# A change to a kernel

A Trainium2 kernel in raw Bass. Each change is traced through the code before it is run; then its result is given, and at the end why.

## The inputs

From the reference program:

~~~python
kernel_name = 'mk_gnn_ffn_d1_gnn_r8_512a59'
~~~

The reference program's inputs, by name, type and shape:

~~~text
x: float32 [3750, 256]
src: int32 [123750]
dst: int32 [123750]
edge_type_8: int32 [123750]
L0_gnn_conv_weights: float32 [8, 4, 256, 64]
L0_gnn_attn_l: float32 [8, 4, 64]
L0_gnn_attn_r: float32 [8, 4, 64]
L0_gnn_h_bias: float32 [256]
L0_ffn_W_gat: float32 [256, 16]
L0_ffn_att_src: float32 [4, 4]
L0_ffn_att_dst: float32 [4, 4]
L0_ffn_b_gat: float32 [16]
L0_ffn_ln_gamma: float32 [16]
L0_ffn_ln_beta: float32 [16]
L0_ffn_W1: float32 [4, 256, 512]
L0_ffn_b1: float32 [4, 512]
L0_ffn_W2: float32 [4, 512, 256]
L0_ffn_b2: float32 [4, 256]
L0_ffn_edge_index: int32 [2, 131072]
~~~

## The kernel

This version passes the check below. Parts that the changes do not touch are left out, as marked.

~~~python
from contextlib import ExitStack, contextmanager
import concourse.bass as bass
from concourse import mybir
F32, BF16, I32, U16 = mybir.dt.float32, mybir.dt.bfloat16, mybir.dt.int32, mybir.dt.uint16
ALU = mybir.AluOpType
ACT = mybir.ActivationFunctionType
AX = mybir.AxisListType.X
P = 128
N = 3750
NB = -(-N // P)
NBP = 32
D = 256
KC = D // P
H = 4
R = 8
# ... lines 16 to 18 left out
X = 4
FF = 2 * D
U = 8
G2 = 2 * U
EPS = 1e-5
SLOPE = 0.2
BIG = 1.0e30
# ... lines 26 to 31 left out
        self.slots = -(-(self.raw + NB) // G2) * G2
        self.tiles = -(-self.slots // P)
        self.lane = self.tiles * P
        self.rels = types
        self.er = types * H
        self.row = row
        self.feats = feats
        self.out = feats + H
REL = Graph("rel", -(-E1 // P), R, H, D)
ROUTE = Graph("route", E2 // P + NB, 1, X * H + H, X * H)
def row_bcast(ap, parts=P):
    return bass.AP(ap.tensor, ap.offset, [[0, parts]] + [list(x) for x in ap.ap])
class Chain:
    def __init__(self, eng, sem, step=None, per_step=0, before=0):
        self.eng, self.sem, self.step, self.per_step, self.before, self.n = eng, sem, step, per_step, before, 0
    def link(self, ins):
        ins.then_inc(self.sem, 1)
        self.n += 1
        at = self.before + self.n
        self.eng.wait_ge(self.sem, at if self.step is None else self.step * self.per_step + at)
    def end(self):
        assert self.step is None or self.n == self.per_step, (self.n, self.per_step)
@contextmanager
def stage(nc, name=""):
    sems = []
    with ExitStack() as ctx:
        def sb(label, shape, dt=F32):
            return ctx.enter_context(nc.sbuf_tensor(name + label, shape, dt))
        def ps(label, shape, dt=F32):
            return ctx.enter_context(nc.psum_tensor(name + label, shape, dt))
        def sem(label):
            sems.append(nc.alloc_semaphore(name + label))
            return sems[-1]
        yield sb, ps, sem
# ... lines 66 to 68 left out
def each_step(eng, steps, body):
    body(0)
    with eng.Fori(1, steps) as i:
        body(i)
def wait_before_reuse(eng, sem, step, per_step, at=0):
    if not (isinstance(step, int) and step == 0):
# ... lines 75 to 80 stand in the diff
    with stage(nc) as (_, _, sem):
        filled = sem("const_filled")
        made = sem("const_made")
        with nc.Block() as block:
            @block.gpsimd
            def _(pool):
                nc.gpsimd.memset(C.ident[:, :], 0.0).then_inc(filled, 1)
                nc.gpsimd.memset(C.before[:, :], 1.0).then_inc(filled, 1)
# ... lines 89 to 95 stand in the diff
                                        base=0, pattern=[[-1, P]], channel_multiplier=1).then_inc(made, 1)
                nc.gpsimd.affine_select(out=C.after[:, :], in_=C.after[:, :], compare_op=ALU.is_gt, fill=0.0,
# ... lines 98 to 102 left out
            def _(dve):
                dve.wait_ge(made, 5)
                nc.vector.tensor_copy(C.count[:, :], C.count_i[:, :]).then_inc(filled, 1)
                nc.vector.tensor_copy(C.part[:, :], C.part_i[:, :]).then_inc(filled, 1)
def prepare_edges(nc, C, g, S, src_in, dst_in, type_in):
    T = g.raw_tiles
    W = T * P
    with stage(nc, g.name + "_") as (sb, ps, sem):
# ... lines 111 to 118 left out
        rows = sb("pe_rows", [P, T, 2, P], U16)
# ... lines 120 to 122 left out
        filled = sem("pe_filled")
# ... lines 124 to 128 left out
        chain = sem("pe_chain")
# ... lines 130 to 202 left out
def onehot(nc, C, out, values, width):
    return nc.vector.tensor_tensor(out, bc(values, [1, U], [0, width]), bc(C.count[:, 0:1], [0, U], [1, width]),
                                   ALU.is_equal)
def count_edges(nc, C, g, S):
    steps = g.raw // G2
    with stage(nc, g.name + "_") as (sb, ps, sem):
        low = [sb(f"ce_low{h}", [P, U, P], BF16) for h in range(2)]
        blk = [sb(f"ce_blk{h}", [P, U, NBP], BF16) for h in range(2)]
        size = sb("ce_size", [P, NBP])
        size_i = sb("ce_size_i", [P, NBP], I32)
        ends = sb("ce_ends", [P, NBP])
        zeros = sb("ce_zeros", [P, NBP])
        starts = sb("ce_starts", [P, NBP])
        chunk_i = sb("ce_chunk_i", [P, g.tiles], I32)
# ... lines 217 to 223 stand in the diff
        one = sem("ce_onehot_ready")
        used = [sem(f"ce_onehot_used{h}") for h in range(2)]
        cleared = sem("ce_cleared")
# ... lines 227 to 229 left out
        chain = sem("ce_chain")
        stored = sem("ce_stored")
        numbered = sem("ce_numbered")
        numbers_ready = sem("ce_numbers_ready")
        with nc.Block() as block:
            @block.gpsimd
            def _(pool):
                nc.gpsimd.memset(free[:, :], (FREE_LO + 256 * FREE_HI) << 15).then_inc(numbered, 1)
                nc.gpsimd.iota(chunk_i[:, :], [[P * P, g.tiles]], base=0, channel_multiplier=P).then_inc(numbered, 1)
            @block.sync
            def _(sp):
# ... lines 241 to 250 stand in the diff
                def step(i):
                    for h in range(2):
                        wait_before_reuse(dve, used[h], i, 1)
                        at = i * G2 + h * U
                        onehot(nc, C, low[h][:, :, :], S.lo[:, bass.ds(at, 1)], P)
                        onehot(nc, C, blk[h][:, :, :], S.hi[:, bass.ds(at, 1)], NBP).then_inc(one, 1)
# ... lines 257 to 269 left out
                ch.link(nc.vector.scalar_tensor_tensor(size[:, :], S.start[:, :], -1.0, S.counts[:, :], ALU.add,
                                                       ALU.add))
                ch.link(nc.vector.tensor_scalar(S.last[:, :], size[:, :], 0.0, None, ALU.max))
                dve.wait_ge(numbered, 2)
                ch.link(nc.vector.tensor_copy(chunk_f[:, :], chunk_i[:, :]))
# ... lines 275 to 282 stand in the diff
                def step(i):
                    for h in range(2):
                        pe.wait_ge(one, i * 2 + h + 1)
                        for u in range(U):
                            last = nc.tensor.matmul(counts_ps[:, 0:NBP], low[h][:, u, :], blk[h][:, u, :],
                                                    start=False, stop=False)
                        last.then_inc(used[h], 1)
# ... lines 290 to 292 left out
                pe.wait_ge(chain, 1)
# ... lines 294 to 296 left out
def scatter_edges(nc, C, g, S):
    steps = g.raw // G2
    with stage(nc, g.name + "_") as (sb, ps, sem):
        low = [sb(f"se_low{h}", [P, U, P], BF16) for h in range(2)]
        blk = [sb(f"se_blk{h}", [P, U, NBP], BF16) for h in range(2)]
        low_t = [sb(f"se_low_t{h}", [P, U, P]) for h in range(2)]
        rows = [sb(f"se_rows{h}", [P, U, 2, P], U16) for h in range(2)]
# ... lines 304 to 311 left out
        look = [ps(f"se_look{h}", [P, 512]) for h in range(2)]
        rows_in = [sem(f"se_rows_in{h}") for h in range(2)]
# ... lines 314 to 316 left out
        looked = sem("se_looked")
        picked = sem("se_picked")
        matched = sem("se_matched")
        slots = sem("se_slots_ready")
        chain = sem("se_chain")
        begun = sem("se_scatter_begun")
        sent = [sem(f"se_sent{h}") for h in range(2)]
        with nc.Block() as block:
            @block.sync
            def _(sp):
                def load_rows(i, h):
                    wait_before_reuse(sp, matched, i, 2, h - 1)
                    chunk = S.key_rows[bass.ds(i * G2 + h * U, U), :, :]
                    sp.dma_start(rows[h][:, :, :, :].rearrange("p u k e -> p (u k e)"),
                                 row_bcast(chunk.rearrange("u k e -> (u k e)"))).then_inc(rows_in[h], 16)
                def step(i):
                    load_rows(i, 0)
                    load_rows(i, 1)
# ... lines 335 to 338 left out
            def _(dve):
                ch0 = Chain(dve, chain)
                ch0.link(nc.vector.tensor_copy(table[0][:, 0, :], S.start[:, :]))
                def onehots(i, h):
# ... lines 343 to 345 left out
                    dve.wait_ge(rows_in[h], i * 16 + 16)
                    nc.vector.tensor_scalar(low_t[h][:, :, :], rows[h][:, :, 1, :], C.part[:, 0:1], None,
                                            ALU.is_equal).then_inc(one, 1)
                def matches(i, h):
                    for u in range(U):
                        ins = nc.vector.scalar_tensor_tensor(
# ... lines 352 to 359 stand in the diff
                        onehots(*ahead(i, h))
                        dve.wait_ge(grown, i * 2 + h + 1)
                        ch.link(nc.vector.tensor_tensor(
                            table[h][:, 1:, :], grow[h][:, 0:U * NBP].rearrange("p (u b) -> p u b", b=NBP),
                            bc(table[h][:, 0, 0:1], [0, U], [1, NBP]), ALU.add))
                        nc.vector.tensor_copy(table[1 - h][:, 0, :], table[h][:, U, :]).then_inc(tables, 1)
                        matches(*ahead(i, h))
                        dve.wait_ge(looked, i * 2 + h + 1)
# ... lines 368 to 415 left out
def read_slots(nc, C, g, S):
    T = g.tiles
    W = T * P
    with stage(nc, g.name + "_") as (sb, ps, sem):
# ... lines 420 to 429 left out
        chain = sem("rs_chain")
        split = sem("rs_split")
        stored = sem("rs_stored")
# ... lines 433 to 437 left out
            def _(sp):
                sp.dma_start(packed[:, :].rearrange("p (t e) -> p t e", e=P),
                             S.sorted.rearrange("(t p e) o -> p t (e o)", p=P, e=P)).then_inc(loaded, 16)
                sp.wait_ge(split, 1)
                sp.dma_start(S.low_rows.rearrange("(t p) e -> p t e", p=P), low_u[:, :, :]).then_inc(stored, 16)
                sp.wait_ge(stored, 16)
# ... lines 444 to 470 left out
def score_edges(nc, C, g, S):
    steps = g.slots // G2
    with stage(nc, g.name + "_") as (sb, ps, sem):
        index = [sb(f"sc_index{h}", [P, U], I32) for h in range(2)]
        got = [sb(f"sc_got{h}", [P, U, g.row]) for h in range(2)]
        rows = [sb(f"sc_rows{h}", [P, U, P], U16) for h in range(2)]
        low_t = [sb(f"sc_low_t{h}", [P, U, P]) for h in range(2)]
        type1 = [sb(f"sc_type{h}", [P, U, R]) for h in range(2)]
        pick = [sb(f"sc_pick{h}", [P, U, g.rels, H]) for h in range(2)]
        dest = [sb(f"sc_dest{h}", [P, U, H]) for h in range(2)]
        both = [sb(f"sc_sum{h}", [P, U, H]) for h in range(2)]
        score = [sb(f"sc_score{h}", [P, U * H]) for h in range(2)]
        turned = [sb(f"sc_turned{h}", [U * H, P]) for h in range(2)]
        look = [ps(f"sc_look{h}", [P, 512]) for h in range(2)]
        turn = [ps(f"sc_turn{h}", [P, 512]) for h in range(2)]
# ... lines 486 to 492 stand in the diff
        chain = sem("sc_chain")
        scored = sem("sc_scored")
        turn_done = sem("sc_turn_done")
        kept = sem("sc_kept")
        turn_copied = sem("sc_turn_copied")
        stored = [sem(f"sc_stored{h}") for h in range(2)]
# ... lines 499 to 519 stand in the diff
                            nc.gpsimd.indirect_dma_start(
                                got[h][:, u, :], None, S.score_table,
                                bass.IndirectOffsetOnAxis(ap=index[h][:, u:u + 1], axis=0)).then_inc(gathered[h], 16)
# ... lines 523 to 537 stand in the diff
                            ch.link(nc.vector.tensor_tensor(
                                pick[h][:, :, :, :], found.rearrange("p (u r h) -> p u r h", r=R, h=H),
                                bc(type1[h][:, 0, 0:1], [R, U], [1, R], [0, H]), ALU.mult))
# ... lines 541 to 545 left out
                        dve.wait_ge(gathered[h], (i * 16 + 16) * U)
# ... lines 547 to 554 stand in the diff
                            score[h][:, :], both[h][:, :, :].rearrange("p u h -> p (u h)"), SLOPE,
# ... lines 556 to 576 stand in the diff
                def step(i):
                    for h in range(2):
                        at = i * G2 + h * U
                        act.wait_ge(scored, i * 2 + h + 1)
                        nc.scalar.copy(S.score[:, bass.ds(at * H, U * H)], score[h][:, :]).then_inc(kept, 1)
                        act.wait_ge(turn_done, i * 2 + h + 1)
                        wait_before_reuse(act, stored[h], i, 16)
                        nc.scalar.copy(turned[h][:, :], turn[h][0:U * H, 0:P]).then_inc(turn_copied, 1)
# ... lines 585 to 590 left out
def node_maxima(nc, C, g, S):
    T, L = g.tiles, g.lane
    full, part = divmod(g.slots, T)
    with stage(nc, g.name + "_") as (sb, ps, sem):
# ... lines 595 to 597 left out
        score = sb("nm_score", [P, H, L])
        peak = sb("nm_peak", [P, L, H])
# ... lines 600 to 604 left out
        index = sb("nm_index", [P, NBP], I32)
        across = [ps(f"nm_across{i}", [P, 512]) for i in range(2)]
        cleared = sem("nm_cleared")
        loaded = sem("nm_loaded")
        chain = sem("nm_chain")
# ... lines 610 to 612 left out
        stored = sem("nm_stored")
        gathered = sem("nm_gathered")
        with nc.Block() as block:
# ... lines 616 to 639 left out
            def _(dve):
# ... lines 641 to 666 left out
                ins.then_inc(peaks, 1)
            @block.tensor
            def _(pe):
                pe.wait_ge(diag_ready, 1)
                nc.tensor.matmul(across[0][:, :], C.ones[:, :], diag[:, 0:H, :].rearrange("p h q -> p (h q)"),
                                 start=True, stop=True)
                nc.tensor.matmul(across[1][:, 0:P], C.ones[:, :], diag[:, H, :], start=True,
# ... lines 674 to 681 stand in the diff
        rows = [sb(f"su_rows{h}", [P, U, P], U16) for h in range(2)]
        low_t = [sb(f"su_low_t{h}", [P, U, P]) for h in range(2)]
        low = [sb(f"su_low{h}", [P, U, P]) for h in range(2)]
# ... lines 685 to 789 stand in the diff
                    for h in range(2):
# ... lines 791 to 797 stand in the diff
        mean = sb(f"{name}_mean", [P, NB])
        var = sb(f"{name}_var", [P, NB])
        std = sb(f"{name}_std", [P, NB])
        chain = sem(f"{name}_chain")
# ... lines 802 to 819 left out
            def _(act):
                act.wait_ge(var_ready, 1)
                nc.scalar.activation(std[:, :], var[:, :], ACT.Sqrt).then_inc(std_ready, 1)
def load_nodes(nc, S, x_in):
    last = N - (NB - 1) * P
    with stage(nc) as (_, _, sem):
        cleared = sem("ln_cleared")
# ... lines 827 to 829 left out
            def _(pool):
                nc.gpsimd.memset(S.x[:, NB - 1, :], 0.0).then_inc(cleared, 1)
            @block.sync
            def _(sp):
                sp.dma_start(S.x[:, 0:NB - 1, :],
                             x_in[0:(NB - 1) * P, :].rearrange("(t p) d -> p t d", p=P)).then_inc(loaded, 16)
                sp.wait_ge(cleared, 1)
                sp.dma_start(S.x[0:last, NB - 1, :], x_in[(NB - 1) * P:N, :]).then_inc(loaded, 16)
                sp.wait_ge(loaded, 32)
# ... lines 839 to 847 left out
        feats = [sb(f"rf_feats{h}", [P, R * D]) for h in range(2)]
        parts = [sb(f"rf_parts{h}", [P, RH]) for h in range(2)]
        turn = ps("rf_turn", [P, 512])
        banks = [ps(f"rf_bank{q}", [P, 512]) for q in range(4)]
        part = ps("rf_part", [P, 512])
        loaded = sem("rf_loaded")
        chain = sem("rf_chain")
# ... lines 855 to 863 left out
        stored = [sem(f"rf_stored{h}") for h in range(2)]
# ... lines 865 to 888 left out
            def _(pool):
                def step(i):
                    for h in range(2):
                        wait_before_reuse(pool, turn_done, i, 2, h - 1)
                        nc.gpsimd.tensor_copy(tile[h][:, :], S.normed[:, bass.ds(i * 2 + h, 1), :].rearrange(
                            "p t d -> p (t d)")).then_inc(tile_ready, 1)
                each_step(pool, NB // 2, step)
# ... lines 896 to 960 left out
        chain = sem("aa_chain")
        with nc.Block() as block:
            @block.sync
            def _(sp):
                sp.dma_start(bias[:, :], row_bcast(bias_in)).then_inc(loaded, 16)
# ... lines 966 to 977 left out
def routing_features(nc, C, S, w_in, src_in, dst_in):
    XH = X * H
    WIDTH = XH + 2 * H
# ... lines 981 to 986 left out
        feats = [sb(f"gf_feats{h}", [P, XH + H]) for h in range(2)]
# ... lines 988 to 990 left out
        chain = sem("gf_chain")
# ... lines 992 to 997 left out
        kept = sem("gf_kept")
        stored = [sem(f"gf_stored{h}") for h in range(2)]
# ... lines 1000 to 1005 left out
                def step(i):
                    for h in range(2):
                        sp.wait_ge(copied, i * 2 + h + 1)
                        sp.dma_start(S.score_table[bass.ds((i * 2 + h) * P, P), :], feats[h][:, :]).then_inc(stored[h], 16)
# ... lines 1010 to 1013 left out
            def _(pool):
                def step(i):
                    for h in range(2):
                        wait_before_reuse(pool, turn_done, i, 2, h - 1)
                        nc.gpsimd.tensor_copy(tile[h][:, :], S.normed[:, bass.ds(i * 2 + h, 1), :].rearrange(
                            "p t d -> p (t d)")).then_inc(tile_ready, 1)
                each_step(pool, NB // 2, step)
# ... lines 1021 to 1039 left out
            def _(act):
                def step(i):
                    for h in range(2):
                        act.wait_ge(turn_done, i * 2 + h + 1)
                        nc.scalar.copy(turned[h][:, :, :].rearrange("p k n -> p (k n)"),
                                       turn[h][:, 0:KC * P]).then_inc(turn_copied, 1)
                each_step(act, NB // 2, step)
# ... lines 1047 to 1064 left out
def route(nc, C, S, bias_in, gamma_in, beta_in):
    XH = X * H
    with stage(nc) as (sb, ps, sem):
        rows = sb("ro_rows", [P, 3, XH])
# ... lines 1069 to 1074 left out
        score = sb("ro_score", [P, NB, X])
# ... lines 1076 to 1081 left out
        chain = sem("ro_chain")
# ... lines 1083 to 1088 left out
            def _(sp):
                for s, a in enumerate((bias_in, gamma_in, beta_in)):
                    sp.dma_start(rows[:, s, :], row_bcast(a)).then_inc(loaded, 16)
            @block.scalar
            def _(act):
                act.wait_ge(var_ready, 1)
                nc.scalar.activation(std[:, :], var[:, :], ACT.Sqrt).then_inc(std_ready, 1)
                act.wait_ge(shifted, 1)
                nc.scalar.activation(power[:, :, :].rearrange("p b x -> p (b x)"),
                                     score[:, :, :].rearrange("p b x -> p (b x)"), ACT.Exp).then_inc(powered, 1)
# ... lines 1099 to 1143 left out
GT = 3
def experts(nc, C, S, w1_in, b1_in, w2_in, b2_in, out):
    FT = FF // P
    XF = X * FT
    GN = GT * P
    groups = NB // GT
    last = N - (NB - 1) * P
    with stage(nc) as (sb, ps, sem):
# ... lines 1152 to 1156 left out
        tiles = sb("ex_tiles", [P, GT, D])
# ... lines 1158 to 1171 left out
        added = sem("ex_added")
        stored = sem("ex_stored")
        with nc.Block() as block:
# ... lines 1175 to 1188 left out
            def _(pool):
                def step(i):
                    wait_before_reuse(pool, turn_done, i, KC)
                    nc.gpsimd.tensor_copy(tiles[:, :, :], S.normed[:, bass.ds(i * GT, GT), :]).then_inc(tiles_ready, 1)
                each_step(pool, groups, step)
# ... lines 1194 to 1242 left out
            def _(dve):
                def step(i):
                    for n in range(GT * X):
# ... lines 1246 to 1251 left out
                        nc.vector.scalar_tensor_tensor(row, down[n % 4][:, 0:D], gate, row, ALU.mult,
                                                       ALU.add).then_inc(added, 1)
# ... lines 1254 to 1256 left out
def graph_space(nc, g):
    S = Space()
    def dram(name, shape, dt=F32):
        return nc.dram_tensor(f"{g.name}_{name}", shape, dt, kind="Internal").ap()
# ... lines 1261 to 1267 stand in the diff
    S.peak_table = dram("peak_table", [g.tiles * P * P, H])
    return S
def attend(nc, C, g, S, src, dst, typ, features, finish):
    with stage(nc, g.name + "_") as (sb, _, _):
# ... lines 1272 to 1278 stand in the diff
            W = g.raw_tiles * P
            S.lo, S.hi, S.key = (sb(f"{name}", [P, W]) for name in ("lo", "hi", "key"))
            S.packed = sb(f"packed", [P, W], I32)
# ... lines 1282 to 1285 left out
        with stage(nc, g.name + "_") as (sb, _, _):
            W = g.tiles * P
# ... lines 1288 to 1294 stand in the diff
            score_edges(nc, C, g, S)
# ... lines 1296 to 1298 left out
def gnn_moe_kernel(nc, x, src, dst, edge_type, conv_w, attn_l, attn_r, h_bias, w_gat, att_src, att_dst, b_gat,
                   ln_gamma, ln_beta, w1, b1, w2, b2, edge_index, out):
    rel, routing = graph_space(nc, REL), graph_space(nc, ROUTE)
    with stage(nc) as (sb, _, _):
        C = Space()
        C.ident = sb("ident", [P, P])
        C.before = sb("before", [P, P])
# ... lines 1306 to 1311 stand in the diff
        C.part = sb("part", [P, 1])
# ... lines 1313 to 1357 left out
~~~

## The check

Each version is built for the chip and then run in the instruction-level simulator with its race detector on. The run must end, and the outputs must be finite and agree with the reference within bounds. A version can fail by a data race, a semaphore race, a deadlock, NaN or inf, wrong values, a read of memory that it has not written, or a refusal by the build. The simulator fills memory that was never written with NaN and refuses most reads of bytes that still belong to an earlier tile.

## Change 1, to the kernel above

~~~diff
--- before.py
+++ after.py
@@ -75,6 +75,14 @@
         eng.wait_ge(sem, step * per_step + at)
 def bc(ap, *dims):
     return bass.AP(ap.tensor, ap.offset, [list(ap.ap[0])] + [list(x) for x in dims])
+def ahead(i, h):
+    return (i, 1) if h == 0 else (i + 1, 0)
+def places(eng, S, what, first, width):
+    row = S.place_row[0:1, what, bass.ds(first, U)]
+    _, values = eng.bass.values_load_multi_w_load_instructions(
+        row, engines=[eng.engine], min_val=0, max_val=(NB - 1) * width,
+        skip_runtime_bounds_check_because="count_edges makes them from blocks that it holds below NB")
+    return values
 def turns(tiles, arrays):
     return [(k, t, min(4, tiles - t)) for k in range(arrays) for t in range(0, tiles, 4)]
 def constants(nc, C):
@@ -89,7 +97,8 @@
                 nc.gpsimd.memset(C.after[:, :], 1.0).then_inc(filled, 1)
                 nc.gpsimd.memset(C.ones[:, :], 1.0).then_inc(filled, 1)
                 nc.gpsimd.memset(C.zero_bf[:, :], 0.0).then_inc(filled, 1)
-                pool.wait_ge(filled, 5)
+                nc.gpsimd.memset(C.zero_wide[:, :], 0.0).then_inc(filled, 1)
+                pool.wait_ge(filled, 6)
                 nc.gpsimd.affine_select(out=C.ident[:, :], in_=C.ident[:, :], compare_op=ALU.not_equal, fill=1.0,
                                         base=0, pattern=[[-1, P]], channel_multiplier=1).then_inc(made, 1)
                 nc.gpsimd.affine_select(out=C.before[:, :], in_=C.before[:, :], compare_op=ALU.is_gt, fill=0.0,
@@ -217,7 +226,7 @@
         chunk_f = sb("ce_chunk_f", [P, g.tiles])
         past = sb("ce_past", [P, g.tiles, NBP])
         blocks = sb("ce_blocks", [P, g.tiles])
-        blocks_i = sb("ce_blocks_i", [P, g.tiles], I32)
+        places_i = sb("ce_places_i", [P, 3, g.tiles], I32)
         free = sb("ce_free", [P, g.tiles * P], I32)
         counts_ps = ps("ce_counts", [P, 512])
         sums_ps = ps("ce_sums", [P, 512])
@@ -241,10 +250,11 @@
                 sp.wait_ge(numbered, 2)
                 sp.dma_start(S.sorted.rearrange("(p l) o -> p (l o)", p=P), free[:, :]).then_inc(stored, 16)
                 sp.wait_ge(numbers_ready, 1)
-                sp.dma_start(S.block_dram.rearrange("(t p) -> p t", p=P), blocks_i[:, :],
+                sp.dma_start(S.place_dram.rearrange("k (t p) -> p k t", p=P), places_i[:, :, :],
                              allow_slow_non_contiguous=True).then_inc(stored, 16)
                 sp.wait_ge(stored, 32)
-                sp.dma_start(S.block_row[0:1, :], S.block_dram.rearrange("(o c) -> o c", o=1)).then_inc(stored, 16)
+                sp.dma_start(S.place_row[0:1, :, :],
+                             S.place_dram.rearrange("(o k) c -> o k c", o=1)).then_inc(stored, 16)
                 sp.wait_ge(stored, 48)
             @block.vector
             def _(dve):
@@ -275,8 +285,10 @@
                 ch.link(nc.vector.tensor_tensor(past[:, :, :], bc(ends[:, 0:1], [0, g.tiles], [1, NBP]),
                                                 bc(chunk_f[:, 0:1], [1, g.tiles], [0, NBP]), ALU.is_le))
                 ch.link(nc.vector.tensor_reduce(blocks[:, :], past[:, :, 0:NB], AX, ALU.add))
-                nc.vector.tensor_scalar(blocks_i[:, :], blocks[:, :], float(NB - 1), None,
-                                        ALU.min).then_inc(numbers_ready, 1)
+                for k, width in enumerate((g.er, H, g.out if g is REL else PLACE)):
+                    ins = nc.vector.tensor_scalar(places_i[:, k, :], blocks[:, :], float(NB - 1), float(width), ALU.min,
+                                                  ALU.mult)
+                ins.then_inc(numbers_ready, 1)
             @block.tensor
             def _(pe):
                 nc.tensor.matmul(counts_ps[:, 0:NBP], C.zero_bf[:, :], C.zero_bf[:, 0:NBP], start=True, stop=False)
@@ -352,8 +364,6 @@
                             match[h][:, u, :], rows[h][:, u, 0, :], S.key[:, bass.ds(i * G2 + h * U + u, 1)],
                             C.before[:, :], ALU.is_equal, ALU.mult, accum_out=rank[h][:, u:u + 1])
                     ins.then_inc(matched, 1)
-                def ahead(i, h):
-                    return (i, 1) if h == 0 else (i + 1, 0)
                 def step(i):
                     ch = Chain(dve, chain, i, 4, 1)
                     for h in range(2):
@@ -486,7 +496,7 @@
         index_ready = sem("sc_index_ready")
         begun = sem("sc_begun")
         gathered = [sem(f"sc_gathered{h}") for h in range(2)]
-        got_used = [sem(f"sc_got_used{h}") for h in range(2)]
+        got_used = sem("sc_got_used")
         rows_in = [sem(f"sc_rows_in{h}") for h in range(2)]
         low_ready = sem("sc_low_ready")
         looked = sem("sc_looked")
@@ -499,21 +509,20 @@
         with nc.Block() as block:
             @block.sync
             def _(sp):
-                def step(i):
-                    for h in range(2):
-                        wait_before_reuse(sp, low_ready, i, 2, h - 1)
-                        sp.dma_start(rows[h][:, :, :].rearrange("p u e -> p (u e)"), row_bcast(
-                            S.low_rows[bass.ds(i * G2 + h * U, U), :].rearrange("u e -> (u e)"))).then_inc(
-                                rows_in[h], 16)
+                def load_rows(i, h):
+                    wait_before_reuse(sp, low_ready, i, 2, h - 1)
+                    sp.dma_start(rows[h][:, :, :].rearrange("p u e -> p (u e)"), row_bcast(
+                        S.low_rows[bass.ds(i * G2 + h * U, U), :].rearrange("u e -> (u e)"))).then_inc(rows_in[h], 16)
+                def step(i):
+                    load_rows(i, 0)
+                    load_rows(i, 1)
                 each_step(sp, steps, step)
+                load_rows(steps, 0)
+                sp.wait_ge(rows_in[0], 16 * (steps + 1))
             @block.gpsimd
             def _(pool):
                 def step(i):
                     for h in range(2):
-                        wait_before_reuse(pool, got_used[h], i, 1)
-                        pool.sem_inc(begun, 1)
-                        nc.gpsimd.tensor_copy(index[h][:, :],
-                                              S.slot_row[:, bass.ds(i * G2 + h * U, U)]).then_inc(index_ready, 1)
                         pool.wait_ge(index_ready, i * 2 + h + 1)
                         pool.sem_inc(begun, 1)
                         for u in range(U):
@@ -523,15 +532,20 @@
                 each_step(pool, steps, step)
             @block.vector
             def _(dve):
+                def next_index(i, h):
+                    nc.vector.tensor_copy(index[h][:, :],
+                                          S.slot_row[:, bass.ds(i * G2 + h * U, U)]).then_inc(index_ready, 1)
+                def compare(i, h):
+                    if g is REL:
+                        onehot(nc, C, type1[h][:, :, :], S.slot_type[:, bass.ds(i * G2 + h * U, 1)], R)
+                    dve.wait_ge(rows_in[h], i * 16 + 16)
+                    nc.vector.tensor_scalar(low_t[h][:, :, :], rows[h][:, :, :], C.part[:, 0:1], None,
+                                            ALU.is_equal).then_inc(low_ready, 1)
                 def step(i):
                     ch = Chain(dve, chain, i, 4)
                     for h in range(2):
                         at = i * G2 + h * U
-                        if g is REL:
-                            onehot(nc, C, type1[h][:, :, :], S.slot_type[:, bass.ds(at, 1)], R)
-                        dve.wait_ge(rows_in[h], i * 16 + 16)
-                        nc.vector.tensor_scalar(low_t[h][:, :, :], rows[h][:, :, :], C.part[:, 0:1], None,
-                                                ALU.is_equal).then_inc(low_ready, 1)
+                        compare(*ahead(i, h))
                         dve.wait_ge(looked, i * 2 + h + 1)
                         found = look[h][:, 0:U * g.er]
                         if g is REL:
@@ -547,8 +561,9 @@
                         if g is ROUTE:
                             nc.vector.tensor_copy(S.kept[:, bass.ds(at, U), :], got[h][:, :, 0:g.feats])
                         nc.vector.tensor_tensor(both[h][:, :, :], found, got[h][:, :, g.row - H:g.row],
-                                                ALU.add).then_inc(got_used[h], 1)
-                        dve.wait_ge(got_used[h], i + 1)
+                                                ALU.add).then_inc(got_used, 1)
+                        dve.wait_ge(got_used, i * 2 + h + 1)
+                        next_index(i + 1, h)
                         wait_before_reuse(dve, turn_done, i, 2, h - 1)
                         wait_before_reuse(dve, kept, i, 2, h - 1)
                         nc.vector.scalar_tensor_tensor(
@@ -556,21 +571,26 @@
                             both[h][:, :, :].rearrange("p u h -> p (u h)"), ALU.mult, ALU.max).then_inc(scored, 1)
                     if g is REL:
                         ch.end()
+                next_index(0, 0)
+                next_index(0, 1)
+                compare(0, 0)
                 each_step(dve, steps, step)
             @block.tensor
             def _(pe):
-                def step(i):
-                    for h in range(2):
-                        at = i * G2 + h * U
-                        pe.wait_ge(low_ready, i * 2 + h + 1)
-                        for u in range(U):
-                            b = pe.value_load(S.block_row[0:1, bass.ds(at + u, 1)], min_val=0, max_val=NB - 1)
-                            last = nc.tensor.matmul(look[h][:, u * g.er:(u + 1) * g.er], low_t[h][:, u, :],
-                                                    S.dest_table[:, bass.ds(b * g.er, g.er)], start=True, stop=True)
-                        last.then_inc(looked, 1)
+                def look_up(i, h):
+                    at = places(pe, S, 0, i * G2 + h * U, g.er)
+                    pe.wait_ge(low_ready, i * 2 + h + 1)
+                    for u in range(U):
+                        last = nc.tensor.matmul(look[h][:, u * g.er:(u + 1) * g.er], low_t[h][:, u, :],
+                                                S.dest_table[:, bass.ds(at[u], g.er)], start=True, stop=True)
+                    last.then_inc(looked, 1)
+                def step(i):
+                    for h in range(2):
+                        look_up(*ahead(i, h))
                         pe.wait_ge(scored, i * 2 + h + 1)
                         wait_before_reuse(pe, turn_copied, i, 2, h - 1)
                         nc.tensor.transpose(turn[h][0:U * H, 0:P], score[h][:, :], C.ident[:, :]).then_inc(turn_done, 1)
+                look_up(0, 0)
                 each_step(pe, steps, step)
             @block.scalar
             def _(act):
@@ -674,8 +694,9 @@
                                  stop=True).then_inc(spread, 1)
 def sum_edges(nc, C, g, S):
     steps = g.slots // G2
-    banks = 4
     hd = g.feats // H
+    own = 4 if g is REL else U
+    banks = 6
     with stage(nc, g.name + "_") as (sb, ps, sem):
         index = [sb(f"su_index{h}", [P, U], I32) for h in range(2)]
         got = [sb(f"su_got{h}", [P, U, g.feats]) for h in range(2)] if g is REL else None
@@ -685,105 +706,180 @@
         under = [sb(f"su_under{h}", [P, U * H]) for h in range(2)]
         weight = [sb(f"su_weight{h}", [P, U, H]) for h in range(2)]
         terms = [sb(f"su_terms{h}", [P, U, g.out]) for h in range(2)]
-        look = [ps(f"su_look{h}", [P, 512]) for h in range(2)]
-        total = [ps(f"su_total{b}", [P, 512]) for b in range(banks)]
+        look = ps("su_look", [P, 512])
+        if g is REL:
+            total = [ps(f"su_total{b}", [P, 512]) for b in range(banks)]
+        else:
+            all_sums = ps("su_all", [P, 1024])
         index_ready = sem("su_index_ready")
         begun = sem("su_begun")
         gathered = [sem(f"su_gathered{h}") for h in range(2)]
         rows_in = [sem(f"su_rows_in{h}") for h in range(2)]
+        low_t_ready = sem("su_low_t_ready")
         low_ready = sem("su_low_ready")
         looked = sem("su_looked")
         chain = sem("su_chain")
         lowered = sem("su_lowered")
         weighed = sem("su_weighed")
-        ready = sem("su_terms_ready")
+        weights_ready = sem("su_weights_ready")
+        dve_ready = sem("su_dve_terms_ready")
+        act_ready = sem("su_act_terms_ready")
         totalled = sem("su_totalled")
         added = sem("su_added")
         cleared = sem("su_cleared")
         with nc.Block() as block:
             @block.sync
             def _(sp):
-                def step(i):
-                    for h in range(2):
-                        wait_before_reuse(sp, low_ready, i, 2, h - 1)
-                        sp.dma_start(rows[h][:, :, :].rearrange("p u e -> p (u e)"), row_bcast(
-                            S.low_rows[bass.ds(i * G2 + h * U, U), :].rearrange("u e -> (u e)"))).then_inc(
-                                rows_in[h], 16)
-                each_step(sp, steps, step)
+                def load_rows(i, h):
+                    wait_before_reuse(sp, low_t_ready, i, 2, h - 1)
+                    sp.dma_start(rows[h][:, :, :].rearrange("p u e -> p (u e)"), row_bcast(
+                        S.low_rows[bass.ds(i * G2 + h * U, U), :].rearrange("u e -> (u e)"))).then_inc(rows_in[h], 16)
+                def step(i):
+                    load_rows(i, 0)
+                    load_rows(i, 1)
+                each_step(sp, steps + 1, step)
+                for h in range(2):
+                    sp.wait_ge(rows_in[h], 16 * (steps + 1))
+            def compare_rows(i, h, eng):
+                eng.wait_ge(rows_in[h], i * 16 + 16)
+                if g is ROUTE:
+                    eng.sem_inc(begun, 1)
+                tensor = nc.vector if g is REL else nc.gpsimd
+                return tensor.tensor_scalar(low_t[h][:, :, :], rows[h][:, :, :], C.part[:, 0:1], None, ALU.is_equal)
             @block.gpsimd
             def _(pool):
-                nc.gpsimd.memset(S.sums[:, :], 0.0).then_inc(cleared, 1)
-                def step(i):
-                    for h in range(2):
-                        wait_before_reuse(pool, ready, i, 2, h - 1)
+                def gather(i):
+                    for h in range(2):
+                        wait_before_reuse(pool, act_ready, i, 2, h - 1)
                         pool.sem_inc(begun, 1)
-                        nc.gpsimd.tensor_copy(index[h][:, :],
-                                              S.slot_row[:, bass.ds(i * G2 + h * U, U)]).then_inc(index_ready, 1)
                         pool.wait_ge(index_ready, i * 2 + h + 1)
                         pool.sem_inc(begun, 1)
                         for u in range(U):
                             nc.gpsimd.indirect_dma_start(
                                 got[h][:, u, :], None, S.feature_table,
                                 bass.IndirectOffsetOnAxis(ap=index[h][:, u:u + 1], axis=0)).then_inc(gathered[h], 16)
+                def compare(i):
+                    for h in range(2):
+                        wait_before_reuse(pool, looked, i, 2, h - 1)
+                        pool.sem_inc(begun, 1)
+                        compare_rows(i, h, pool).then_inc(low_t_ready, 1)
                 if g is REL:
-                    each_step(pool, steps, step)
+                    nc.gpsimd.memset(S.sums[:, :], 0.0).then_inc(cleared, 1)
+                    each_step(pool, steps, gather)
+                else:
+                    each_step(pool, steps + 1, compare)
             @block.vector
             def _(dve):
-                dve.wait_ge(cleared, 1)
-                def step(i):
-                    ch = Chain(dve, chain, i, 2)
-                    for h in range(2):
-                        at = i * G2 + h * U
-                        dve.wait_ge(rows_in[h], i * 16 + 16)
-                        nc.vector.tensor_scalar(low_t[h][:, :, :], rows[h][:, :, :], C.part[:, 0:1], None,
-                                                ALU.is_equal).then_inc(low_ready, 1)
-                        onehot(nc, C, low[h][:, :, :], S.slot_low[:, bass.ds(at, 1)], P)
-                        dve.wait_ge(looked, i * 2 + h + 1)
-                        ch.link(nc.vector.tensor_tensor(under[h][:, :], S.score[:, bass.ds(at * H, U * H)],
-                                                        look[h][:, 0:U * H], ALU.subtract))
-                        nc.vector.tensor_scalar(under[h][:, :], under[h][:, :], 0.0, None, ALU.min).then_inc(lowered, 1)
+                def next_index(i, h):
+                    nc.vector.tensor_copy(index[h][:, :],
+                                          S.slot_row[:, bass.ds(i * G2 + h * U, U)]).then_inc(index_ready, 1)
+                def compare_low(i, h, first, n):
+                    return nc.vector.tensor_tensor(
+                        low[h][:, first:first + n, :], bc(S.slot_low[:, bass.ds(i * G2 + h * U + first, 1)], [1, n], [0, P]),
+                        bc(C.count[:, 0:1], [0, n], [1, P]), ALU.is_equal)
+                def lower(i, h, ch):
+                    at = i * G2 + h * U
+                    dve.wait_ge(looked, i * 2 + h + 1)
+                    ch.link(nc.vector.tensor_tensor(under[h][:, :], S.score[:, bass.ds(at * H, U * H)],
+                                                    look[:, h * U * H:(h + 1) * U * H], ALU.subtract))
+                    nc.vector.tensor_scalar(under[h][:, :], under[h][:, :], 0.0, None, ALU.min).then_inc(lowered, 1)
+                def weigh(i, h):
+                    if g is REL:
+                        dve.wait_ge(gathered[h], (i * 16 + 16) * U)
+                        feats = got[h][:, 0:own, :]
+                    else:
+                        feats = S.kept[:, bass.ds(i * G2 + h * U, U), :]
+                    dve.wait_ge(weighed, i * 2 + h + 1)
+                    nc.vector.tensor_tensor(
+                        terms[h][:, 0:own, 0:g.feats].rearrange("p u (h d) -> p u h d", h=H),
+                        feats.rearrange("p u (h d) -> p u h d", h=H),
+                        bc(weight[h][:, 0, 0:1], [H, own], [1, H], [0, hd]), ALU.mult).then_inc(dve_ready, 1)
+                def add_total(i, h, u, place):
+                    n = h * U + u
+                    dve.wait_ge(totalled, i * G2 + n + 1)
+                    if not (isinstance(i, int) and n == 0):
+                        dve.wait_ge(added, i * G2 + n)
+                    sums = S.sums[:, bass.ds(place, g.out)]
+                    nc.vector.tensor_tensor(sums, sums, total[n % banks][:, 0:g.out], ALU.add).then_inc(added, 1)
+                def step(i):
+                    ch = Chain(dve, chain, i, 2, 2)
+                    for h in range(2):
+                        weigh(i, h)
+                        nxt = ahead(i, h)
+                        lower(*nxt, ch)
                         if g is REL:
-                            dve.wait_ge(gathered[h], (i * 16 + 16) * U)
-                            feats = got[h][:, :, :].rearrange("p u (h d) -> p u h d", h=H)
+                            next_index(i + 1, h)
+                            at = places(dve, S, 2, i * G2 + h * U, g.out)
+                            for u in range(U):
+                                if u == 3:
+                                    compare_rows(i + 1, h, dve).then_inc(low_t_ready, 1)
+                                if u % 2:
+                                    ins = compare_low(*nxt, u - 1, 2)
+                                if u == U - 1:
+                                    ins.then_inc(low_ready, 1)
+                                add_total(i, h, u, at[u])
                         else:
-                            feats = S.kept[:, bass.ds(at, U), :].rearrange("p u (h d) -> p u h d", h=H)
-                        dve.wait_ge(weighed, i * 2 + h + 1)
-                        nc.vector.tensor_copy(terms[h][:, :, g.feats:g.out], weight[h][:, :, :])
-                        nc.vector.tensor_tensor(
-                            terms[h][:, :, 0:g.feats].rearrange("p u (h d) -> p u h d", h=H), feats,
-                            bc(weight[h][:, 0, 0:1], [H, U], [1, H], [0, hd]), ALU.mult).then_inc(ready, 1)
+                            wait_before_reuse(dve, totalled, nxt[0], 2, nxt[1] - 1)
+                            compare_low(*nxt, 0, U).then_inc(low_ready, 1)
+                    ch.end()
+                first = Chain(dve, chain)
+                first.link(nc.vector.memset(S.score[:, g.slots * H:], 0.0))
+                if g is REL:
+                    dve.wait_ge(cleared, 1)
+                    next_index(0, 0)
+                    next_index(0, 1)
+                    compare_rows(0, 0, dve).then_inc(low_t_ready, 1)
+                    compare_rows(0, 1, dve).then_inc(low_t_ready, 1)
+                compare_low(0, 0, 0, U).then_inc(low_ready, 1)
+                lower(0, 0, first)
+                each_step(dve, steps, step)
+                if g is ROUTE:
+                    dve.wait_ge(totalled, 2 * steps + 1)
+                    nc.vector.tensor_copy(
+                        S.sums[:, :].rearrange("p (b c) -> p b c", b=NB),
+                        all_sums[:, :].rearrange("p (b c) -> p b c", c=PLACE)[:, 0:NB, 0:g.out])
+            @block.tensor
+            def _(pe):
+                def look_up(i, h):
+                    at = places(pe, S, 1, i * G2 + h * U, H)
+                    pe.wait_ge(low_t_ready, i * 2 + h + 1)
+                    for u in range(U):
+                        last = nc.tensor.matmul(look[:, (h * U + u) * H:(h * U + u + 1) * H], low_t[h][:, u, :],
+                                                S.peak[:, bass.ds(at[u], H)], start=True, stop=True)
+                    last.then_inc(looked, 1)
+                def step(i):
+                    for h in range(2):
+                        look_up(*ahead(i, h))
+                        if g is ROUTE:
+                            at = places(pe, S, 2, i * G2 + h * U, PLACE)
+                        pe.wait_ge(low_ready, i * 2 + h + 1)
+                        pe.wait_ge(dve_ready, i * 2 + h + 1)
+                        pe.wait_ge(weights_ready, i * 2 + h + 1)
                         for u in range(U):
                             n = h * U + u
-                            b = dve.value_load(S.block_row[0:1, bass.ds(at + u, 1)], min_val=0, max_val=NB - 1)
-                            dve.wait_ge(totalled, i * G2 + n + 1)
-                            wait_after(dve, added, i, n)
-                            block_sums = S.sums[:, bass.ds(b * g.out, g.out)]
-                            nc.vector.tensor_tensor(block_sums, block_sums, total[n % banks][:, 0:g.out],
-                                                    ALU.add).then_inc(added, 1)
-                def wait_after(eng, sem_, i, n):
-                    if not isinstance(i, int) or n:
-                        eng.wait_ge(sem_, i * G2 + n)
-                each_step(dve, steps, step)
-            @block.tensor
-            def _(pe):
-                def step(i):
-                    for h in range(2):
-                        at = i * G2 + h * U
-                        pe.wait_ge(low_ready, i * 2 + h + 1)
-                        blocks = []
-                        for u in range(U):
-                            b = pe.value_load(S.block_row[0:1, bass.ds(at + u, 1)], min_val=0, max_val=NB - 1)
-                            last = nc.tensor.matmul(look[h][:, u * H:(u + 1) * H], low_t[h][:, u, :],
-                                                    S.peak[:, bass.ds(b * H, H)], start=True, stop=True)
-                        last.then_inc(looked, 1)
-                        pe.wait_ge(ready, i * 2 + h + 1)
-                        for u in range(U):
-                            n = h * U + u
-                            if not isinstance(i, int) or n >= banks:
-                                pe.wait_ge(added, i * G2 + n - banks + 1)
-                            nc.tensor.matmul(total[n % banks][:, 0:g.out], low[h][:, u, :], terms[h][:, u, :],
-                                             start=True, stop=True).then_inc(totalled, 1)
+                            if u == own:
+                                pe.wait_ge(act_ready, i * 2 + h + 1)
+                            if g is REL:
+                                if not (isinstance(i, int) and n < banks):
+                                    pe.wait_ge(added, i * G2 + n - banks + 1)
+                                nc.tensor.matmul(total[n % banks][:, 0:g.out], low[h][:, u, :], terms[h][:, u, :],
+                                                 start=True, stop=True).then_inc(totalled, 1)
+                            else:
+                                last = nc.tensor.matmul(all_sums[:, bass.ds(at[u], g.out)], low[h][:, u, :],
+                                                        terms[h][:, u, :], start=False, stop=False)
+                        if g is ROUTE:
+                            last.then_inc(totalled, 1)
+                if g is ROUTE:
+                    for b in range(2):
+                        nc.tensor.matmul(all_sums[:, b * 512:(b + 1) * 512], C.zero_bf[:, :], C.zero_wide[:, :],
+                                         start=True, stop=False)
+                look_up(0, 0)
                 each_step(pe, steps, step)
+                if g is ROUTE:
+                    for b in range(2):
+                        last = nc.tensor.matmul(all_sums[:, b * 512:(b + 1) * 512], C.zero_bf[:, :],
+                                                C.zero_wide[:, :], start=False, stop=True)
+                    last.then_inc(totalled, 1)
             @block.scalar
             def _(act):
                 def step(i):
@@ -791,7 +887,23 @@
                         act.wait_ge(lowered, i * 2 + h + 1)
                         nc.scalar.activation(weight[h][:, :, :].rearrange("p u h -> p (u h)"), under[h][:, :],
                                              ACT.Exp).then_inc(weighed, 1)
+                        act.wait_ge(weighed, i * 2 + h + 1)
+                        if g is REL:
+                            wait_before_reuse(act, totalled, i, G2, h * U - U)
+                        else:
+                            wait_before_reuse(act, totalled, i, 2, h - 1)
+                        nc.scalar.copy(terms[h][:, :, g.feats:g.out], weight[h][:, :, :]).then_inc(weights_ready, 1)
+                        if g is REL:
+                            act.wait_ge(gathered[h], (i * 16 + 16) * U)
+                        for u in range(own, U):
+                            for k in range(H):
+                                ins = nc.scalar.activation(terms[h][:, u, k * hd:(k + 1) * hd],
+                                                           got[h][:, u, k * hd:(k + 1) * hd], ACT.Copy,
+                                                           scale=weight[h][:, u, k:k + 1])
+                        if g is REL:
+                            ins.then_inc(act_ready, 1)
                 each_step(act, steps, step)
+PLACE = 32
 def normalise(nc, C, S, name):
     with stage(nc) as (sb, ps, sem):
         square = sb(f"{name}_square", [P, NB, D])
@@ -1261,7 +1373,7 @@
     S.key_rows = dram("key_rows", [g.raw_tiles * P, 2, P], U16)
     S.sorted = dram("sorted", [g.tiles * P * P, 1], I32)
     S.low_rows = dram("low_rows", [g.tiles * P, P], U16)
-    S.block_dram = dram("block", [g.tiles * P], I32)
+    S.place_dram = dram("place", [3, g.tiles * P], I32)
     S.score_table = dram("score_table", [NB * P * g.rels, g.row])
     S.feature_table = dram("feature_table", [NB * P * g.rels, g.feats]) if g is REL else None
     S.score_rows = dram("score_rows", [g.slots, H, P])
@@ -1272,7 +1384,7 @@
         S.counts = sb(f"counts", [P, NBP])
         S.start = sb(f"start", [P, NBP])
         S.last = sb(f"last", [P, NBP], I32)
-        S.block_row = sb(f"block_row", [1, g.tiles * P], I32)
+        S.place_row = sb("place_row", [1, 3, g.tiles * P], I32)
         S.dest_table = sb(f"dest_table", [P, NB * g.er])
         S.sums = sb(f"sums", [P, NB * g.out])
         with stage(nc, g.name + "_") as (sb, _, _):
@@ -1288,7 +1400,7 @@
             S.slot_row = sb(f"slot_row", [P, W], I32)
             S.slot_low = sb(f"slot_low", [P, W])
             S.slot_type = sb(f"slot_type", [P, W]) if g is REL else None
-            S.score = sb(f"score", [P, g.slots * H])
+            S.score = sb("score", [P, (g.slots + U) * H])
             S.peak = sb(f"peak", [P, NB * H])
             S.kept = sb(f"kept", [P, g.slots, g.feats]) if g is ROUTE else None
             read_slots(nc, C, g, S)
@@ -1306,6 +1418,7 @@
         C.after = sb("after", [P, P])
         C.ones = sb("ones", [P, P])
         C.zero_bf = sb("zero_bf", [P, P], BF16)
+        C.zero_wide = sb("zero_wide", [P, 512], BF16)
         C.count_i = sb("count_i", [P, P], I32)
         C.part_i = sb("part_i", [P, 1], I32)
         C.count = sb("count", [P, P])
~~~

### Trace

1. Hunks, in order.
- `ahead`, `places` added: eight register values per call from `S.place_row[0:1, what, ...]`.
- `constants`: `zero_wide` memset, `filled` wait raised to 6.
- `count_edges`: `places_i` [P,3,tiles], `place_dram`, `place_row`.
- `scatter_edges`: local `ahead` dropped.
- `score_edges`: one `got_used`; index copy moves to the vector engine; compare and look-up run one half ahead; one extra row load.
- `sum_edges`: `look` goes from two PSUM tensors to one; `total` goes from 4 to 6 banks, or `all_sums` (1024 fp32) for ROUTE; terms split with the scalar engine; new semaphores.
- `graph_space`, `attend`, kernel: `place_*`, `S.score` wider by U, `zero_wide`.

2. Constants. Six memsets each increment `filled`, and the wait is 6. `C.zero_wide` is [P,512] BF16 and is written before any use.

3. Places. NB=30. REL has er=32, out=260; ROUTE has er=4, out=20. Largest starts: 29·32=928 in `dest_table` of 960; 29·4 in `peak` of 120; 29·260 in `sums` of 7800; 29·32=928, +20=948, in `all_sums` of 1024. A 20-wide piece at a multiple of 32 never crosses column 512. Only the last of the three writes of `places_i` increments `numbers_ready`; vector work is in a strict FIFO, so the two earlier ones are done too. `stored` reaches 32 before the read back of DRAM. This closes.

4. Reads past the end. `next_index(i + 1, h)` at i=steps-1 reads `slot_row` at slots..slots+15, and the last look-up reads places at slots..slots+7. The width is tiles·128. E1, E2 and `raw` are left out, so the room cannot be formed; nothing printed shows an overrun. `S.score` has (slots+U)·H columns, and the tail is memset before `lower(steps, 0)`.

5. `score_edges`, rows. compare(i,h) is increment 2i+h+1 of `low_ready`; the load waits 2i+h-1, the previous use of `rows[h]`. The last compare is (steps,0), which waits for 16(steps+1), supplied by `load_rows(steps, 0)`. Closed.

6. `score_edges`, gathers. Can a gather overwrite `got[h]` while it is read? `index_ready` is 2 at the start, then 2(i+1)+h+1 after `dve.wait_ge(got_used, i * 2 + h + 1)`. The gather for i+1 waits exactly that value, and `index[h]` is rewritten only after `gathered[h]` is full. Safe.

7. `score_edges`, PSUM. The two look tensors are separate banks here. look_up(i,1) writes `look[1]`, last read in (i-1,1); the tensor engine has passed `scored` ≥ 2i. look_up(i+1,0) follows `scored` ≥ 2i+1. `low_t[1]` is rewritten after `looked` ≥ 2i. No cycle: compare(ahead) precedes the vector engine's wait on `looked`.

8. `sum_edges` REL, hand count. `low_t_ready`: 2 at the start, then one per half at u==3. look_up(1,0) needs 3, given in step 0, h=0. `low_ready`: 1 at the start, then one per half. For n=6 the tensor engine waits `added` ≥ 1, and add 0's own wait is only `totalled` ≥ 1. The scalar engine waits `totalled` ≥ 16i+8h-8. `Chain(..., i, 2, 2)` starts from 2, which the memset and lower(0,0) give. No deadlock shows.

9. `sum_edges` buffers. `weight[h]` is rewritten after `lowered` for (i+1,h), issued after weigh(i,h) in the same FIFO. `terms` columns divide: vector 0:own features, scalar the rest and feats:out. `got[h]` waits `act_ready` and `index_ready`, the latter after weigh. `low[h]` is rewritten after all its totals (REL) or the added `totalled` wait (ROUTE). All ordered.

10. `sum_edges` ROUTE accumulation. Both banks are opened with a `start=True` matmul over 512 columns each, later matmuls use `start=False`, and the vector copy waits 2·steps+1, which the closing matmul supplies. The Pool `compare(i)` touches SBUF only and waits `looked` ≥ 2i+h-1.

11. The shared look bank. Before, `look[h]` had one bank per half. Now `look = ps("su_look", [P, 512])` is one 2 KiB bank: half 0 takes columns 0..31, half 1 columns 32..63. Does a tensor write of one half meet a vector read of the other? The Trainium skill's PSUM page says that two engines on one bank and quadrant collide even at disjoint columns, and that PSUM must be guarded by bank.

12. REL start. The vector engine has incremented `low_t_ready` twice, then `lower(0, 0, first)` waits `looked` ≥ 1 and reads `look[:, 0:32]`. The tensor engine issues `look_up(0, 0)`, which gives `looked`=1, then body(0) at once calls `look_up(0, 1)`: it loads registers and waits only `low_t_ready` ≥ 2, already due. It writes columns 32..63 on all 128 partitions. No wait on `lowered` or `chain` stands between, so neither access orders the other.

13. Does REL close it later? Before look_up(1,0) the tensor engine issues n=6 and 7, needing `added` ≥ 1 and 2; those adds come after lower(0,1). Later, matmul n=15 needs `added` ≥ 16i+10, after lower(i+1,0). So REL is exposed only at the start.

14. ROUTE has no `added` wait. After weigh(i,0) gives `dve_ready`=2i+1 the vector engine goes on to lower(i,1), reading columns 32..63; the tensor engine runs eight small matmuls and look_up(i+1,0), writing columns 0..31. Its waits are `low_t_ready`, which Pool may have given since `looked` ≥ 2i+1, and those before the matmuls; none covers lower(i,1). The pair is unordered every half.

15. Bank count. REL uses 1+6=7 and ROUTE 1+2=3 of 8, so space does not fail. Register supply for the grouped loads is not printed.

16. Weighing. Counts, reuse waits and closing loads hold. The fault met first is step 12: the tensor write of `look` for half 1 against the vector read of half 0 in one bank, with nothing between them; ROUTE repeats it. The detector is expected to report a PSUM bank conflict. The remaining doubt is whether it reports disjoint columns of a bank that do not overlap in time.

Verdict before the run: it fails with a data race (chance of passing: 27 in 100).

### Result

The version failed with a data race.

~~~text
PsumBankConflict: PSUM bank conflict (core 0): DVE READ(rel_su_look) and the earlier PE WRITE(rel_su_look) both use PSUM bank 0, partitions 0-31, and nothing orders them: the earlier instruction is PE instruction #4508 and engine DVE is only synchronized with PE instructions through #4500.
Prior Instruction I-3108 :  PE Matmult out=[dt.float32@rel_su_look_set+60:[[512, 128], [1, 4]]] in=[dt.float32@rel_peak_set:R[PE_tmp_3106][[120, 128], [1, 4]], dt.float32@rel_su_low_t1_set+896:[[1024, 128], [1, 128]]] start_tensor_calc=True stop_tensor_calc=True tile_size=(128, 128) tile_position=(0, 0)  update:S[rel_su_looked]++1
Current Instruction I-2512 : DVE TensorTensor wait:S[rel_su_looked]>=1 out=[dt.float32@rel_su_under0_set:[[32, 128], [1, 32]]] in=[dt.float32@rel_score_set:[[4064, 128], [1, 32]], dt.float32@rel_su_look_set:[[512, 128], [1, 32]]] op=AluOpType.subtract  update:S[rel_su_chain]++1
~~~

## Trying a fix

Step 12 found this: PE #4508 writes `rel_su_look` from column 60, half 1, while DVE, synchronized only through #4500, reads columns 0-31. Each later look-up must wait for the previous half's `lowered`; this keeps one look bank and covers ROUTE (step 14).

~~~diff
--- before.py
+++ after.py
@@ -850,4 +850,5 @@
                 def step(i):
                     for h in range(2):
+                        pe.wait_ge(lowered, i * 2 + h + 1)
                         look_up(*ahead(i, h))
                         if g is ROUTE:
~~~

Increment 2i+h+1 of `lowered` follows the chained read of `look` for (i,h), so the next look-up comes after it. That read needs only the look-up already issued, hence no cycle; increment 2i+h+2 needs the look-up behind this wait, hence no semaphore race. The bank total stays 7 for REL and 3 for ROUTE. The main risk is a second fault elsewhere that the first one hid. Chance of passing: 86 in 100.

The patched version passed the check.

The patched version passed, which bears out the REL cure and an unbroken wait order; it was not run on a chip. No run reported the ROUTE pair before the patch. The patch cures the fault and keeps one bank, but gives up overlap of the next look-up with the current subtract and clamp. "Each later look-up must wait" is too strong for REL: after its start the `added` waits of step 13 already order the pair, so there only the first look-up ahead needs the new wait. ROUTE needs it in every half. The clamp does not touch PSUM, so only the wait for the subtract is needed. "needs only the look-up already issued" is too narrow: `lower(i, 1)` follows `weigh(i, 0)`, with its own waits, though none needs the blocked look-up.

## Why change 1 failed

The rule is in the message and on the Trainium skill's PSUM page: two engines must not use one bank and quadrant at once, disjoint columns included. The starting kernel kept these accesses apart in two ways. Each half had its own `look[h]` tensor, hence its own bank. The next look-up also came after `pe.wait_ge(ready, i * 2 + h + 1)`, and the vector engine gave `ready` only after its read of the current half. The change took away both. A run on a chip can go wrong if the accesses overlap in time: that page reports an error status and wrong read data.

The trace in hindsight. The verdict before the run was right. Step 12 decided it, with the bank rule from step 11. Step 14's ROUTE pair was not reached by the failing run; by the code it is real, and in the patched version the `lowered` wait orders it. Step 4 rested on left-out sizes. The message settles them for REL: a score row of 4064 gives 4064/4-8=1008 slots, so 8 tiles or 1024 columns, exactly covering the extra 16 slots. Step 15's register supply was unseen; the build did not refuse it. Step 16's doubt is settled: disjoint columns of one bank are reported.

To carry over. When a change runs a look-up one half ahead and merges two PSUM tensors into one bank, check that a wait orders every tensor write against the vector read of the other half, even where the columns are disjoint.
